# A change to a kernel

A Trainium2 kernel in Tile for eight cores. Each change is traced through the code before it is run; then its result is given, and at the end why.

## The inputs

From the reference program:

~~~python
kernel_name = 'mk_metaformer_d1_conv_nhwc1024_r4_d81d26'
~~~

The reference program's inputs, by name, type and shape, before any split over the cores:

~~~text
x: bfloat16 [1, 64, 32, 256]
L0_conv_pairs: bfloat16 [1, 32, 32, 32]
L0_conv_ln_m_g: bfloat16 [64]
L0_conv_ln_m_b: bfloat16 [64]
L0_conv_ln_p_g: bfloat16 [32]
L0_conv_ln_p_b: bfloat16 [32]
L0_conv_Wq: bfloat16 [64, 64]
L0_conv_Wk: bfloat16 [64, 64]
L0_conv_Wv: bfloat16 [64, 64]
L0_conv_Wg: bfloat16 [64, 64]
L0_conv_bg: bfloat16 [64]
L0_conv_Wb: bfloat16 [32, 8]
L0_conv_Wo: bfloat16 [64, 64]
L0_conv_bo: bfloat16 [64]
L0_ffn_router_w: bfloat16 [256, 8]
L0_ffn_router_b: bfloat16 [8]
L0_ffn_gate_w: bfloat16 [8, 256, 512]
L0_ffn_gate_b: bfloat16 [8, 512]
L0_ffn_up_w: bfloat16 [8, 256, 512]
L0_ffn_up_b: bfloat16 [8, 512]
L0_ffn_down_w: bfloat16 [8, 512, 256]
L0_ffn_down_b: bfloat16 [8, 256]
~~~

## The kernel

This version passes the check below.

~~~python
import numpy as np
import ml_dtypes
from concourse import mybir
import concourse.bass as bass
from concourse.libnrt import PhysicalAddress
from concourse.replica_groups import get_dma_mask_from_physical, logical_to_physical_core_id
F = mybir.dt.float32
B = mybir.dt.bfloat16
H = mybir.dt.float16
ACT = mybir.ActivationFunctionType
ALU = mybir.AluOpType
AX = mybir.AxisListType
G8 = [list(range(8))]
def input_shard_spec():
    return {"x": (None, None, None, ("core_a", "core_b", "hbm"))}
def _consts():
    p = np.arange(128)
    eye = np.eye(128)
    bd64 = (p[:, None] // 64 == p[None, :] // 64).astype(np.float64)
    c1 = eye - bd64 / 64
    j1 = bd64 / 64
    ct = eye - 1.0 / 256
    jn = -np.ones((128, 128)) / 256
    jp = np.ones((128, 128)) / 256
    irep = ((p[:, None] >= 64) & (p[:, None] % 32 == p[None, :] % 32)
            & ((p[:, None] // 32) % 2 == (p[None, :] // 32) % 2)).astype(np.float64)
    onesbd = (p[:, None] // 32 == np.arange(32)[None, :] // 8).astype(np.float64)
    nsel = np.zeros((128, 4, 4, 32))
    for q in range(4):
        for h4 in range(4):
            nsel[q * 4 + h4, q, h4, :] = -1.0
    nsel = nsel.reshape(128, 512)
    wbm = (p[:, None] // 32 == np.arange(32)[None, :] // 8).astype(np.float64)
    lm = nsel
    rm = np.tile(irep, (1, 4))
    chn = np.concatenate([eye, lm, rm], axis=1).astype(np.float16)
    cb = np.concatenate([c1, j1, ct, jn, jp, eye, irep, onesbd, wbm], axis=1)
    offs = {}
    o = 0
    for n, w in (("c1", 128), ("j1", 128), ("ct", 128), ("jn", 128), ("jp", 128), ("eye", 128),
                 ("irep", 128), ("onesbd", 32), ("wbm", 32)):
        offs[n] = (o, w)
        o += w
    pair = (p[:, None] % 64 == p[None, :] % 64) / 256.0
    mk = ((p[:, None] % 32) // 8 == np.arange(4)[None, :]).astype(np.float64)
    mv = (p[:, None] // 32 == np.arange(4)[None, :]) / np.sqrt(8.0)
    ms = (p[:, None] // 64 == np.arange(2)[None, :]).astype(np.float64)
    eps = np.tile(np.array([[1e-6, 1e-5]]), (128, 1))
    cf = np.concatenate([pair, mk, mv, ms, eps], axis=1).astype(np.float32)
    return cb.astype(ml_dtypes.bfloat16), offs, cf, chn
def kernel(tc, ins, outs):
    nc = tc.nc
    x = ins["x"][0]
    I = {k.replace("L0_conv_", "").replace("L0_ffn_", ""): v for k, v in ins.items()}
    out = outs[0][0]
    cbn, offs, cfn, chn = _consts()
    cbd = nc.inline_tensor(cbn, name="cb_const")
    cfd = nc.inline_tensor(cfn, name="cf_const")
    chd = nc.inline_tensor(chn, name="ch_const")
    ET = mybir.EngineType
    with tc.sbuf_pool(name="sb", bufs=1) as sb, tc.sbuf_pool(name="wk", bufs=3) as wk, \
            tc.manual_schedule(engines={ET.PE, ET.Activation, ET.DVE}):
        n_ps = [0]
        pool_a = tc.psum_pool(name="psa", bufs=8)
        psp = pool_a.__enter__()
        BUFS = {"b": 8}
        def bank(shape=(128, 512), dt=F, tag="b"):
            n_ps[0] += 1
            return psp.tile(list(shape), dt, name=f"ps{n_ps[0]}", tag=tag, bufs=BUFS[tag])
        def T(name, shape, dt=B):
            return sb.tile(list(shape), dt, name=name)
        xin = T("xin", [128, 1024])
        xf = x.rearrange("h w l -> h (w l)")
        zz = T("zz", [128, 512])
        nc.vector.memset(zz[:], 0.0)
        nc.sync.dma_start(out=xin[:, 0:1008], in_=bass.AP(xf.tensor, xf.offset, [[16, 2], [1024, 64], [1, 1008]]))
        nc.scalar.preload_act_table_set("natural_log_exp_and_others")
        xv = xin[:].rearrange("p (w l) -> p w l", l=32)[:, :, 0:16]
        cf = T("cf", [128, cfn.shape[1]], F)
        cb = T("cb", [128, cbn.shape[1]])
        prs = T("prs", [128, 8, 32])
        nc.sync.dma_start(out=prs[:].rearrange("p a c -> p (a c)"),
                          in_=I["pairs"][0].rearrange("i (q a) c -> (i q) (a c)", q=4))
        nc.sync.dma_start(out=cb[:], in_=cbd[:, :])
        nc.sync.dma_start(out=cf[:], in_=cfd[:, :])
        vec = T("vec", [128, 4])
        for k, n in enumerate(("ln_m_g", "ln_m_b", "bg")):
            nc.sync.dma_start(out=vec[:, k:k + 1],
                                in_=I[n][:].unsqueeze(0).unsqueeze(2).broadcast_to([2, 64, 1]))
        def C(n):
            o, w = offs[n]
            return cb[:, o:o + w]
        pairm = cf[:, 0:128]
        mk = cf[:, 128:132]
        mv = cf[:, 132:136]
        ms = cf[:, 136:138]
        eps6 = cf[:, 138:139]
        eps5 = cf[:, 139:140]
        def dup(w):
            return w[:, :].unsqueeze(0).broadcast_to([2, 64, 64])
        wall = T("wall", [128, 4, 64])
        wv = T("wv", [128, 64])
        for k, n in enumerate(("Wq", "Wk", "Wg")):
            nc.sync.dma_start(out=wall[:, k, :], in_=dup(I[n]))
        nc.sync.dma_start(out=wv[:], in_=dup(I["Wv"]))
        nc.sync.dma_start(out=wall[:, 3, :], in_=dup(I["Wo"]))
        ch = T("ch", [128, chn.shape[1]], H)
        nc.sync.dma_start(out=ch[:], in_=chd[:, :])
        eyeh = ch[:, 0:128]
        lmh = ch[:, 128:640]
        rmh = ch[:, 640:1152].rearrange("p (b n) -> p b n", b=4)
        pgb = T("pgb", [128, 2, 32])
        nc.gpsimd.dma_start(out=pgb[:, 0, :], in_=I["ln_p_g"][:].unsqueeze(0).broadcast_to([128, 32]))
        nc.gpsimd.dma_start(out=pgb[:, 1, :], in_=I["ln_p_b"][:].unsqueeze(0).broadcast_to([128, 32]))
        wbt = T("wbt", [128, 8])
        nc.gpsimd.dma_start(out=wbt[:], in_=I["Wb"][:, :].unsqueeze(0).broadcast_to([4, 32, 8]))
        bobc = T("bobc", [1, 64])
        nc.sync.dma_start(out=bobc[:], in_=I["bo"][:].unsqueeze(0))
        rb = T("rb", [128, 8])
        nc.sync.dma_start(out=rb[:], in_=I["router_b"][:].unsqueeze(0).broadcast_to([128, 8]))
        rw = T("rw", [128, 2, 8])
        gub = T("gub", [64, 128])
        dbt = T("dbt", [8, 256])
        for s in range(2):
            nc.sync.dma_start(out=rw[:, s, :],
                              in_=I["router_w"].rearrange("(r s p) e -> s r p e", r=8, s=2, p=16)[s])
        nc.sync.dma_start(out=gub[0:32, :], in_=I["gate_b"].rearrange("e (t p) -> (e t) p", p=128))
        nc.sync.dma_start(out=gub[32:64, :], in_=I["up_b"].rearrange("e (t p) -> (e t) p", p=128))
        nc.sync.dma_start(out=dbt[:], in_=I["down_b"][:, :])
        gw, uw, dw = [], [], []
        def load_expert(e, after=None):
            ld = []
            g_ = wk.tile([128, 2, 512], B, name="gw", bufs=8)
            u_ = wk.tile([128, 2, 512], B, name="uw", bufs=8)
            d_ = wk.tile([128, 4, 256], B, name="dw", bufs=8)
            for t_, n in ((g_, "gate_w"), (u_, "up_w")):
                src = I[n][e].rearrange("(r s p) i -> s r p i", r=8, s=2, p=16)
                for s in range(2):
                    ld.append(nc.sync.dma_start(out=t_[:, s, :], in_=src[s]))
            ld.append(nc.sync.dma_start(out=d_[:], in_=I["down_w"][e].rearrange("(t p) d -> p t d", p=128)))
            if after is not None:
                for i in ld:
                    tc.add_manual_dep(i.ins, after, mybir.DependencyInfo(
                        mybir.DependencyClass.Sync, mybir.DependencyReason.DATA), reason="behind the exchange")
            gw.append(g_)
            uw.append(u_)
            dw.append(d_)
        for e in range(5):
            load_expert(e)
        wvm = T("wvm", [128, 4, 2, 2, 4, 8])
        nc.vector.memset(wvm[:], 0.0)
        mx = T("mx", [128, 4, 128], H)
        nc.vector.memset(mx[:], 0.0)
        ya = [T(f"ya{t}", [128, 7, 256]) for t in range(2)]
        for t in range(2):
            nc.vector.memset(ya[t][:], 0.0)
        bias = T("bias", [128, 4, 32], H)
        nc.vector.memset(bias[:], 0.0)
        st = T("st", [128, 2, 32], F)
        sq = T("sq", [128, 32, 16], F)
        sta = T("sta", [128, 8, 64], F)
        nc.scalar.activation(sq[:], xv, ACT.Square)
        nc.vector.tensor_reduce(st[:, 0, :], xv, axis=AX.X, op=ALU.add)
        nc.vector.tensor_reduce(st[:, 1, :], sq[:], axis=AX.X, op=ALU.add)
        with tc.collective(replica_groups=G8, shared_outs=[sta[:]], sems=1, stream="st") as cc:
            (recv,) = cc.sems
            inc = cc.remote_dma_broadcast_einops(sta[:], st[:].rearrange("p a w -> p (a w)"),
                                                 remote_sem=recv, repeat="R p f -> S p R f")
            cc.wait_inc(recv, inc, acquire=[sta[:]])
        wps_ = bank()
        def warm(n, N=512):
            for _ in range(n):
                nc.tensor.matmul(wps_[:, 0:N], lhsT=zz[:, 0:128], rhs=zz[:, 0:N], start=True, stop=True,
                                 skip_group_check=True)
        warm(16)
        xcb = T("xcb", [128, 2, 2, 8, 16])
        for f in range(2):
            nc.scalar.copy(xcb[:, f].rearrange("p b a l -> p a b l"),
                           xv[:, f * 16:f * 16 + 16, :].rearrange("p (a b) l -> p a b l", b=2))
        pst = T("pst", [128, 4, 8], F)
        psq = T("psq", [128, 8, 32], F)
        pxc = T("pxc", [128, 8, 32], F)
        pxn = T("pxn", [128, 8, 32], H)
        nc.vector.tensor_reduce(pst[:, 0, :], prs[:], axis=AX.X, op=ALU.add)
        nc.vector.tensor_scalar_mul(pst[:, 0, :], pst[:, 0, :], 1.0 / 32)
        nc.vector.tensor_tensor(pxc[:], prs[:], pst[:, 0, :].unsqueeze(2).broadcast_to([128, 8, 32]), ALU.subtract)
        nc.scalar.activation(psq[:], pxc[:], ACT.Square)
        nc.vector.tensor_reduce(pst[:, 1, :], psq[:], axis=AX.X, op=ALU.add)
        nc.scalar.activation(pst[:, 2, :], pst[:, 1, :], ACT.Ln, bias=eps5, scale=1.0 / 32)
        nc.scalar.activation(pst[:, 3, :], pst[:, 2, :], ACT.Exp, scale=-0.5)
        nc.gpsimd.tensor_tensor(pxc[:], pxc[:], pst[:, 3, :].unsqueeze(2).broadcast_to([128, 8, 32]), ALU.mult)
        nc.gpsimd.tensor_tensor(pxc[:], pxc[:], pgb[:, 0:1, :].broadcast_to([128, 8, 32]), ALU.mult)
        nc.gpsimd.tensor_tensor(pxn[:], pxc[:], pgb[:, 1:2, :].broadcast_to([128, 8, 32]), ALU.add)
        vecf = T("vecf", [128, 4], F)
        nc.scalar.copy(vecf[:, 0:2], vec[:, 0:2])
        nc.scalar.activation(vecf[:, 2:3], vec[:, 2:3], ACT.Copy, scale=-1.0)
        sts = T("sts", [128, 64], F)
        nc.vector.tensor_reduce(sts[:], sta[:].rearrange("p r f -> p f r"), axis=AX.X, op=ALU.add)
        bdw = T("bdw", [128, 4, 2, 64])
        for s in range(2):
            nc.vector.tensor_scalar(bdw[:, 0:3, s, :], wall[:, 0:3], ms[:, s:s + 1], None, ALU.mult)
        for s in range(2):
            for h4 in range(4):
                nc.vector.tensor_copy(wvm[s * 64:s * 64 + 64, h4, s, :, h4, :],
                                      wv[s * 64:s * 64 + 64].rearrange("p (a h d) -> p a h d", a=2, h=4)[:, :, h4, :])
        mps = bank((128, 64))
        nc.tensor.matmul(mps[:], lhsT=pairm, rhs=sts[:], start=True, stop=True)
        warm(8)
        m2 = T("m2", [128, 32], F)
        var = T("var", [128, 32], F)
        rst = T("rst", [128, 32], F)
        nc.scalar.activation(m2[:], mps[:, 0:32], ACT.Square)
        nc.vector.tensor_sub(var[:], mps[:, 32:64], m2[:])
        nc.scalar.activation(var[:], var[:], ACT.Ln, bias=eps6)
        nc.scalar.activation(rst[:], var[:], ACT.Exp, scale=-0.5)
        xc = T("xc", [128, 32, 16], F)
        xn = T("xn", [128, 32, 16], H)
        nc.vector.tensor_tensor(xc[:], xv, mps[:, 0:32].unsqueeze(2).broadcast_to([128, 32, 16]), ALU.subtract)
        nc.vector.tensor_tensor(xn[:], xc[:], rst[:].unsqueeze(2).broadcast_to([128, 32, 16]), ALU.mult)
        wbb = T("wbb", [128, 4, 8])
        nc.vector.tensor_tensor(wbb[:], wbt[:].unsqueeze(1).broadcast_to([128, 4, 8]),
                                C("wbm").rearrange("p (a h) -> p a h", h=8), ALU.mult)
        xnf = xn[:].rearrange("p w l -> p l w")
        ptp = bank((128, 2, 128), H)
        bps = bank((128, 4, 2, 32))
        vps = bank()
        cps = bank()
        nc.tensor.matmul(cps[:].rearrange("p (l w) -> p l w", w=32), lhsT=C("c1"), rhs=xnf, start=True, stop=True)
        ysq = T("ysq", [128, 512], H)
        nc.scalar.activation(ysq[:], cps[:], ACT.Square)
        for jj in range(2):
            nc.tensor.transpose(ptp[:, jj, :], pxn[:, jj * 4:jj * 4 + 4, :].rearrange("p a c -> p (a c)"), eyeh)
        warm(1)
        nc.tensor.matmul(vps[:], lhsT=C("j1"), rhs=ysq[:], start=True, stop=True)
        ptT = T("ptT", [128, 2, 128], H)
        nc.vector.tensor_copy(ptT[:], ptp[:])
        for q in range(4):
            for jj in range(2):
                nc.tensor.matmul(bps[0:32, q, jj, :],
                                 lhsT=ptT[:, jj, :].rearrange("p (i q) -> p q i", q=4)[:, q, :],
                                 rhs=wbb[:].rearrange("p a h -> p (a h)"), start=True, stop=True)
        bpv = bps[0:32].rearrange("p q j (a h) -> p (q j a) h", h=8)
        for hh in range(2):
            nc.vector.tensor_copy(bias[64 + hh * 32:96 + hh * 32], bpv[:, :, hh * 4:hh * 4 + 4].rearrange("p m h -> p h m"))
        biasf = bias[:].rearrange("p h m -> p (h m)")
        nc.gpsimd.tensor_copy(lmh[64:128].rearrange("p (l f) -> p l f", l=4),
                              biasf[64:128].unsqueeze(1).broadcast_to([64, 4, 128]))
        def BD(k):
            return bdw[:, k].rearrange("p s h -> p (s h)")
        kps, qps = bank(), bank()
        VB = [bank((128, 4, 128)) for _ in range(4)]
        gps = bank()
        def WV(h4):
            return wvm[:, h4].rearrange("p s a h d -> p (s a h d)")
        warm(7)
        rs = T("rs", [128, 512], F)
        nc.scalar.activation(rs[:], vps[:], ACT.Ln, bias=eps5)
        nc.scalar.activation(rs[:], rs[:], ACT.Exp, scale=-0.5)
        y = T("y", [128, 16, 32], H)
        yf = y[:].rearrange("p l w -> p (l w)")
        nc.vector.tensor_tensor(yf, cps[:], rs[:], ALU.mult)
        nc.vector.tensor_scalar(yf, yf, vecf[:, 0:1], vecf[:, 1:2], ALU.mult, ALU.add)
        for k, p_ in ((0, qps), (1, kps), (2, gps)):
            nc.tensor.matmul(p_[:], lhsT=BD(k), rhs=yf, start=True, stop=True)
        qs = T("qs", [128, 16, 32], H)
        kt = T("kt", [128, 16, 32], H)
        kbd = T("kbd", [128, 16, 4, 32], H)
        qbd = T("qbd", [128, 16, 4, 32], H)
        u = T("u", [128, 512], F)
        nc.vector.tensor_copy(qs[:].rearrange("p l n -> p (l n)"), qps[:])
        nc.scalar.copy(kt[:].rearrange("p l n -> p (l n)"), kps[:])
        for g in range(2):
            nc.vector.tensor_scalar(qbd[:, :, g, :], qs[:], mv[:, g:g + 1], None, ALU.mult)
        for g in range(2, 4):
            nc.scalar.activation(qbd[:, :, g, :], qs[:], ACT.Copy, scale=mv[:, g:g + 1])
        for h4 in range(4):
            nc.vector.tensor_scalar(kbd[:, :, h4, :], kt[:], mk[:, h4:h4 + 1], None, ALU.mult)
        vbd = T("vbd", [128, 16, 128], H)
        def v_mm(b):
            for l4 in range(4):
                for h4 in range(4):
                    nc.tensor.matmul(VB[b][h4 * 32:h4 * 32 + 32, l4, :], lhsT=y[:, b * 4 + l4, :], rhs=WV(h4),
                                     start=(l4 == 0), stop=True, skip_group_check=True, tile_position=(0, h4 * 32))
        def v_out(b):
            nc.scalar.copy(vbd[:, b * 4:b * 4 + 4, :], VB[b][:])
        def KB(l):
            return kbd[:, l].rearrange("p h m -> p (h m)")
        def QB(l):
            return qbd[:, l].rearrange("p g n -> p (g n)")
        SB, TB = [None] * 4, [None] * 4
        def s_bias(b):
            SB[b] = bank((128, 4, 128))
            nc.tensor.matmul(SB[b][:], lhsT=C("irep"), rhs=biasf.unsqueeze(1).broadcast_to([128, 4, 128]),
                             start=True, stop=False, skip_group_check=True)
        def s_mm(b):
            for l4 in range(4):
                nc.tensor.matmul(SB[b][:, l4, :], lhsT=QB(b * 4 + l4), rhs=KB(b * 4 + l4),
                                 start=False, stop=True, skip_group_check=True)
        def s_max(b):
            nc.vector.tensor_reduce(mx[:, b, 0:16], SB[b][:].rearrange("p l (h m) -> p (l h) m", m=32), axis=AX.X, op=ALU.max)
        def t_mm(b):
            if TB[b] is None:
                TB[b] = bank((128, 4, 128))
            for l4 in range(4):
                nc.tensor.matmul(TB[b][:, l4, :], lhsT=KB(b * 4 + l4), rhs=QB(b * 4 + l4),
                                 start=(l4 == 0), stop=False, skip_group_check=True)
        E = T("E", [128, 16, 4, 32], H)
        def mx_T(b):
            nc.tensor.transpose(mtp[:, b, :], mx[:, b, :], eyeh)
            nc.vector.tensor_copy(rmh[0:16, b, :], mtp[0:16, b, :])
        def t_exp(b):
            for l4 in range(4):
                nc.tensor.matmul(TB[b][:, l4, :], lhsT=lmh[:, l4 * 128:l4 * 128 + 128],
                                 rhs=rmh[:, b, :], start=False, stop=True, skip_group_check=True)
            nc.scalar.activation(E[:, b * 4:b * 4 + 4].rearrange("p l g n -> p l (g n)"), TB[b][:], ACT.Exp)
        def av(b):
            bk, o = AV[b]
            for g in range(4):
                nc.tensor.matmul(bk[g * 32:g * 32 + 32, 0, o:o + 4, :],
                                 lhsT=C("onesbd"), rhs=E[:, b * 4:b * 4 + 4, g, :], start=True, stop=True,
                                 skip_group_check=True, tile_position=(0, g * 32))
            for l in range(4):
                for g in range(4):
                    nc.tensor.matmul(bk[g * 32:g * 32 + 32, 1, o + l, :],
                                     lhsT=vbd[:, b * 4 + l, g * 32:g * 32 + 32],
                                     rhs=E[:, b * 4 + l, g, :], start=True, stop=True,
                                     skip_group_check=True, tile_position=(0, g * 32))
        for b in range(4):
            v_mm(b)
        for b in range(3):
            s_bias(b)
        for b in range(4):
            v_out(b)
        nc.scalar.activation(u[:], gps[:], ACT.Exp, bias=vecf[:, 2:3], scale=-1.0)
        nc.gpsimd.tensor_scalar(u[:], u[:], 1e18, None, ALU.min)
        for b in range(3):
            s_mm(b)
        s_bias(3)
        s_mm(3)
        TB[0], TB[1], TB[2], TB[3] = [bank((128, 4, 128)) for _ in range(4)]
        mtp = bank((128, 4, 128), H)
        PARTS = ((0, 2), (2, 3), (3, 4))
        avb = [bank((128, 2, 4 * (b1 - b0), 32)) for b0, b1 in PARTS]
        AV = [(avb[0], 0), (avb[0], 4), (avb[1], 0), (avb[2], 0)]
        s_max(0)
        s_max(1)
        mx_T(0)
        s_max(2)
        t_mm(0)
        t_mm(1)
        mx_T(1)
        t_exp(0)
        s_max(3)
        t_mm(2)
        mx_T(2)
        t_exp(1)
        t_mm(3)
        mx_T(3)
        t_exp(2)
        av(0)
        t_exp(3)
        av(1)
        av(2)
        av(3)
        nc.gpsimd.tensor_copy(bdw[:, 3, 0, :], wall[:, 3])
        nc.gpsimd.tensor_copy(bdw[:, 3, 1, :], wall[:, 3])
        nc.vector.memset(bdw[0:64, 3, 1, :], 0.0)
        nc.vector.memset(bdw[64:128, 3, 0, :], 0.0)
        wps = [bank((128, 2, 2, 64)) for _ in range(2)]
        wps_ = bank()
        for f in range(2):
            nc.tensor.matmul(wps[f][:].rearrange("p w s h -> p (w s) h"), lhsT=C("eye")[0:1, 0:1].broadcast_to([1, 128]),
                             rhs=bobc[:].unsqueeze(1).broadcast_to([1, 4, 64]), start=True, stop=False, skip_group_check=True)
        for w4 in range(4):
            nc.tensor.matmul(wps[w4 // 2][:, w4 % 2].rearrange("p s h -> p (s h)"), lhsT=xcb[:, w4 // 2, w4 % 2].rearrange("p w l -> p (w l)"),
                             rhs=C("eye"), start=False, stop=False, skip_group_check=True)
        wc = T("wc", [128, 2, 2, 256], H)
        def centre(a):
            ps_ = bank((128, 2, 256))
            for s in range(2):
                for s2 in range(2):
                    nc.tensor.matmul(ps_[:, s], lhsT=C("ct") if s == s2 else C("jn"), rhs=(gw, uw)[a][0][:, s2, 0:256],
                                     start=(s2 == 0), stop=(s2 == 1))
            return ps_
        wcp = [centre(a) for a in range(2)]
        rden = T("rden", [128, 16, 32], F)
        rl = T("rl", [128, 16, 32], F)
        uv = u[:].rearrange("p (l n) -> p l n", n=32)
        def den(k):
            sl = slice(PARTS[k][0] * 4, PARTS[k][1] * 4)
            nc.vector.scalar_tensor_tensor(rden[:, sl], uv[:, sl], 1.0, avb[k][:, 0], ALU.add, ALU.mult)
        def ln(k):
            sl = slice(PARTS[k][0] * 4, PARTS[k][1] * 4)
            nc.scalar.activation(rl[:, sl], rden[:, sl], ACT.Ln)
        def inv(k):
            sl = slice(PARTS[k][0] * 4, PARTS[k][1] * 4)
            nc.scalar.activation(rl[:, sl], rl[:, sl], ACT.Exp, scale=-1.0)
        den(0)
        den(1)
        ln(0)
        ln(1)
        inv(0)
        inv(1)
        den(2)
        ln(2)
        inv(2)
        at = [T(f"at{f}", [128, 2, 8, 16], H) for f in range(2)]
        x1s = [T(f"x1s{f}", [128, 8, 32], H) for f in range(2)]
        x1r = [T(f"x1r{f}", [128, 8, 2, 16], H) for f in range(2)]
        x1T = T("x1T", [128, 2, 256], H)
        def hv(a, f):
            return a[:, :, f * 16:f * 16 + 16].rearrange("p l (a b) -> p l a b", b=2)
        def mul(k, f):
            sl = slice(PARTS[k][0] * 4, PARTS[k][1] * 4)
            nc.vector.tensor_tensor(at[f][:].rearrange("p b a l -> p l a b")[:, sl], hv(avb[k][:, 1], f),
                                    hv(rl[:, sl], f), ALU.mult)
        for k in range(2):
            for f in range(2):
                mul(k, f)
        for f in range(2):
            mul(2, f)
            for w2 in range(2):
                nc.tensor.matmul(wps[f][:, w2, :, :], lhsT=at[f][:, w2].rearrange("p w l -> p (w l)"),
                                 rhs=bdw[:, 3], start=False, stop=(w2 == 1), skip_group_check=True)
        warm(5)
        for f in range(2):
            cp = nc.vector.tensor_copy if f == 1 else nc.scalar.copy
            for s in range(2):
                cp(x1s[f][:, :, s * 16:s * 16 + 16].rearrange("p S (b h) -> p b S h", h=8),
                   wps[f][:, :, s].rearrange("p w (S h) -> p w S h", S=8))
            with tc.collective(replica_groups=G8, shared_outs=[x1r[f][:]], sems=1, stream=f"a2a{f}") as cc:
                (recv,) = cc.sems
                inc = cc.remote_dma_broadcast_einops(
                    x1r[f][:].rearrange("p a s b -> p a (s b)"), x1s[f][:], remote_sem=recv,
                    rearrange="R (a l) S b -> S (R l) a b", sizes={"a": 8, "l": 16, "b": 32})
                cc.wait_inc(recv, inc, acquire=[x1r[f][:]])
        for a in range(2):
            (nc.scalar.copy if a == 0 else nc.vector.tensor_copy)(wc[:, a], wcp[a][:])
        pool_a.__exit__(None, None, None)
        pool_b = tc.psum_pool(name="psb", bufs=1)
        psp = pool_b.__enter__()
        BUFS = {"b": 5, "y": 3}
        gbp = bank((128, 64), B, "y")
        nc.tensor.transpose(gbp[:], gub[:], C("eye")[0:64, 0:64])
        gbs = T("gbs", [128, 2, 8, 4], F)
        nc.vector.tensor_copy(gbs[:].rearrange("p a e t -> p (a e t)"), gbp[:])
        xT = T("xT", [128, 2, 256], H)
        tsq = T("tsq", [128, 2, 2, 128], H)
        trs = T("trs", [128, 2, 128], F)
        tps = [bank((128, 2, 128)) for f in range(2)]
        tv = [bank((128, 128), F, "y") for f in range(2)]
        GU0 = [None, None]
        def raw(f, a_):
            for a in a_:
                if f == 0:
                    GU0[a] = bank((128, 2, 2, 128))
                for k in range(2):
                    for s in range(2):
                        nc.tensor.matmul(GU0[a][:, k, f].rearrange("p (a b) -> p a b", a=8),
                                         lhsT=wc[:, a, s, k * 128:k * 128 + 128], rhs=x1r[f][:, :, s, :],
                                         start=(s == 0), stop=(s == 1))
        def var(f):
            for s in range(2):
                nc.tensor.matmul(tv[f][:], lhsT=C("jp"), rhs=tsq[:, f, s, :], start=(s == 0), stop=(s == 1))
        for f in range(2):
            for s in range(2):
                for s2 in range(2):
                    nc.tensor.matmul(tps[f][:, s, :].rearrange("p (a b) -> p a b", a=8), lhsT=C("ct") if s == s2 else C("jn"),
                                     rhs=x1r[f][:, :, s2, :], start=(s2 == 0), stop=(s2 == 1))
            gate = nc.scalar.activation(tsq[:, f], tps[f][:], ACT.Square)
            if f == 0:
                raw(0, (0,))
        for e in range(5, 8):
            load_expert(e, gate.ins.name)
        var(0)
        raw(0, (1,))
        var(1)
        raw(1, (0, 1))
        for f in range(2):
            nc.scalar.activation(trs[:, f], tv[f][:], ACT.Ln, bias=eps5)
        for f in range(2):
            nc.scalar.activation(trs[:, f], trs[:, f], ACT.Exp, scale=-0.5)
            nc.vector.tensor_tensor(xT[:].rearrange("p s (h w) -> p s w h", h=8)[:, :, f * 16:f * 16 + 16],
                                    tps[f][:].rearrange("p s (w h) -> p s w h", h=8),
                                    trs[:, f:f + 1, :].broadcast_to([128, 2, 128]).rearrange("p s (w h) -> p s w h", h=8),
                                    ALU.mult)
        nc.scalar.preload_act_table_set("silu_and_others")
        for f in range(2):
            for s in range(2):
                nc.gpsimd.tensor_copy(x1T[:, s].rearrange("p (h w) -> p w h", h=8)[:, f * 16:f * 16 + 16],
                                      x1r[f][:, :, s].rearrange("p a (b h) -> p a b h", h=8))
        acc = T("acc", [128, 2, 256], F)
        PART = ((0, 0, 256), (1, 0, 256))
        yo = [T(f"yo{j}", [128, c1 - c0]) for j, (t, c0, c1) in enumerate(PART)]
        wt = T("wt", [128, 2, 8], F)
        lg = T("lg", [128, 2, 8], F)
        m8 = T("m8", [128, 2, 8], F)
        ge = T("ge", [128, 2, 2, 8], F)
        th = T("th", [128, 2, 4], F)
        wtb = T("wtb", [128, 2, 8])
        wtT = T("wtT", [8, 2, 128])
        def router_logits():
            lps = bank((128, 2, 8), F, "y")
            for t in range(2):
                for s in range(2):
                    nc.tensor.matmul(lps[:, t, :], lhsT=xT[:, s, t * 128:t * 128 + 128], rhs=rw[:, s, :],
                                     start=(s == 0), stop=(s == 1))
            nc.vector.tensor_tensor(lg[:], lps[:], rb[:].unsqueeze(1).broadcast_to([128, 2, 8]), ALU.add)
            for t in range(2):
                nc.vector.max(m8[:, t, :], lg[:, t, :])
            nc.vector.tensor_sub(th[:, :, 0:1], m8[:, :, 0:1], m8[:, :, 1:2])
            for k in range(2):
                nc.vector.tensor_tensor(ge[:, k], lg[:], m8[:, :, k:k + 1].broadcast_to([128, 2, 8]), ALU.is_ge)
        def router_weights():
            nc.scalar.activation(th[:, :, 1:2], th[:, :, 0:1], ACT.Tanh, scale=0.5)
            nc.vector.tensor_scalar(th[:, :, 2:3], th[:, :, 1:2], -0.5, 0.5, ALU.mult, ALU.add)
            nc.vector.tensor_tensor(ge[:, 0], ge[:, 0], th[:, :, 1:2].broadcast_to([128, 2, 8]), ALU.mult)
            nc.vector.tensor_tensor(ge[:, 0], ge[:, 0], th[:, :, 2:3].broadcast_to([128, 2, 8]), ALU.add)
            nc.vector.tensor_tensor(wt[:], ge[:, 0], ge[:, 1], ALU.mult)
            nc.vector.tensor_copy(wtb[:], wt[:])
        def gate_up(e):
            h_ = wk.tile([128, 4, 256], B, name="ht", bufs=8)
            sg = wk.tile([128, 4, 256], B, name="sg")
            for b in range(2):
                early = e == 0 and b == 0
                if early:
                    sc = T("sc", [128, 2, 2, 256], F)
                    for a in range(2):
                        nc.vector.tensor_tensor(sc[:, a], GU0[a][:].rearrange("p k f n -> p k (f n)"),
                                                trs[:].rearrange("p f n -> p (f n)").unsqueeze(1).broadcast_to([128, 2, 256]),
                                                ALU.mult)
                    gp, up = sc[:, 0], sc[:, 1]
                else:
                    gp = bank((128, 2, 256))
                    up = bank((128, 2, 256))
                    def hw(a, f):
                        return a.rearrange("p (h w) -> p h w", h=8)[:, :, f * 16:f * 16 + 16]
                    for f in ((0, 1) if e == 0 else (None,)):
                        for w_, p_ in ((gw, gp), (uw, up)):
                            for k in range(2):
                                it = b * 2 + k
                                for s in range(2):
                                    o_, i_ = p_[:, k, :], xT[:, s, :]
                                    if f is not None:
                                        o_, i_ = hw(o_, f), hw(i_, f)
                                    nc.tensor.matmul(o_, lhsT=w_[e][:, s, it * 128:it * 128 + 128], rhs=i_,
                                                     start=(s == 0), stop=(s == 1))
                for k in range(2):
                    it = b * 2 + k
                    nc.scalar.activation(sg[:, it, :], gp[:, k, :], ACT.Silu, bias=gbs[:, 0, e, it:it + 1])
                    if early:
                        nc.vector.scalar_tensor_tensor(h_[:, it, :].rearrange("p (h w) -> p w h", h=8),
                                                       up[:, k, :].rearrange("p (w h) -> p w h", h=8),
                                                       gbs[:, 1, e, it:it + 1],
                                                       sg[:, it, :].rearrange("p (w h) -> p w h", h=8), ALU.add, ALU.mult)
                    else:
                        nc.vector.scalar_tensor_tensor(h_[:, it, :], up[:, k, :], gbs[:, 1, e, it:it + 1], sg[:, it, :],
                                                       ALU.add, ALU.mult)
                if e == 1:
                    router_logits() if b == 0 else router_weights()
                if e == 3:
                    base_a() if b == 0 else base_b()
            return h_
        def down(e, j):
            t, c0, c1 = PART[j]
            yp = bank((128, c1 - c0), F, "y")
            for it in range(4):
                nc.tensor.matmul(yp[:], lhsT=ht[e][:, it, t * 128:t * 128 + 128], rhs=dw[e][:, it, c0:c1],
                                 start=(it == 0), stop=(it == 3))
            nc.vector.scalar_tensor_tensor(yo[j][:] if e == 7 else acc[:, t, c0:c1], yp[:], wt[:, t, e:e + 1],
                                           acc[:, t, c0:c1], ALU.mult, ALU.add)
        def base_a():
            wtp = bank((8, 2, 128), B, "y")
            for t in range(2):
                nc.tensor.transpose(wtp[:, t, :], wtb[:, t, :], C("eye"))
            nc.scalar.copy(wtT[:], wtp[:])
        def base_b():
            ips = bank((128, 2, 256), F, "y")
            for t in range(2):
                for s in range(2):
                    nc.tensor.matmul(ips[:, t, :].rearrange("p (r s l) -> p s r l", s=2, l=16)[:, s],
                                     lhsT=x1T[:, s, t * 128:t * 128 + 128],
                                     rhs=C("eye").rearrange("p (r l) -> p r l", r=8),
                                     start=(t == 0 and s == 0), stop=False, skip_group_check=True)
            for t in range(2):
                nc.tensor.matmul(ips[:, t, :], lhsT=wtT[:, t, :], rhs=dbt[:], start=False, stop=(t == 1),
                                 skip_group_check=True)
            nc.scalar.copy(acc[:], ips[:])
        ht = []
        for e in range(8):
            ht.append(gate_up(e))
            if e >= 3:
                down(e - 3, 0)
            if e >= 5:
                down(e - 5, 1)
        down(5, 0)
        down(3, 1)
        down(6, 0)
        down(4, 1)
        down(7, 0)
        ov = out.rearrange("(r t q) w c -> t (q w) r c", r=8, t=2)
        def store(j):
            nc.scalar.dma_start(out=ov[j][:, 0:1, :], in_=yo[j][:].unsqueeze(1))
            nc.sync.dma_start(out=ov[j][:, 1:8, :], in_=ya[j][:])
        for e in range(5, 8):
            down(e, 1)
        with tc.collective(replica_groups=G8, shared_outs=[ya[0][:], ya[1][:]], sems=2, stream="out") as cc:
            recv = cc.sems
            for j in range(2):
                for arm in tc.SwitchCoreId([ET.Pool], n=128):
                    r = arm.logical % 8
                    def phys(k):
                        return logical_to_physical_core_id(arm.logical - r + k, arm.node_id_4)
                    if r == 0:
                        total = sum(bin(get_dma_mask_from_physical(phys(k), phys(0))).count("1") for k in range(1, 8))
                        if j == 0:
                            cc.wait_entry_barrier(synchronizes=[ya[0][:], ya[1][:]])
                        cc.wait_inc(recv[j], total, acquire=[ya[j][:]])
                    elif j == 0:
                        to = PhysicalAddress.from_phys(phys(0), node_id=arm.node_id_4)
                        for k in range(2):
                            cc.remote_dma(ya[k][:, r - 1, :], yo[k][:], remote_sem=recv[k], pid=to.pnc,
                                          routing_id=to.rid, dma_engine_mask=get_dma_mask_from_physical(phys(r), phys(0)))
                store(j)
        pool_b.__exit__(None, None, None)
~~~

## The check

Each version is built for the chip and then run in the instruction-level simulator with its race detector on. The run must end, and the outputs must be finite and agree with the reference within bounds. A version can fail by a data race, a semaphore race, a deadlock, NaN or inf, wrong values, a read of memory that it has not written, or a refusal by the build. The simulator fills memory that was never written with NaN and refuses most reads of bytes that still belong to an earlier tile. Tile gives a tile its slot at its first write; tiles of one tag take their slots in the order in which the code first writes them, while other ready work may be reordered; a deadlock over slots is found when the kernel is built.

## Change 1, to the kernel above

~~~diff
--- before.py
+++ after.py
@@ -73,6 +73,8 @@
         xf = x.rearrange("h w l -> h (w l)")
         zz = T("zz", [128, 512])
         nc.vector.memset(zz[:], 0.0)
+        xs = T("xs", [128, 16, 32])
+        nc.sync.dma_start(out=xs[:].rearrange("p w l -> p (w l)"), in_=bass.AP(xf.tensor, xf.offset, [[512, 2], [1024, 64], [1, 512]]))
         nc.sync.dma_start(out=xin[:, 0:1008], in_=bass.AP(xf.tensor, xf.offset, [[16, 2], [1024, 64], [1, 1008]]))
         nc.scalar.preload_act_table_set("natural_log_exp_and_others")
         xv = xin[:].rearrange("p (w l) -> p w l", l=32)[:, :, 0:16]
@@ -156,11 +158,11 @@
             nc.vector.memset(ya[t][:], 0.0)
         bias = T("bias", [128, 4, 32], H)
         nc.vector.memset(bias[:], 0.0)
-        st = T("st", [128, 2, 32], F)
-        sq = T("sq", [128, 32, 16], F)
-        sta = T("sta", [128, 8, 64], F)
-        nc.scalar.activation(sq[:], xv, ACT.Square)
-        nc.vector.tensor_reduce(st[:, 0, :], xv, axis=AX.X, op=ALU.add)
+        st = T("st", [128, 2, 16], F)
+        sq = T("sq", [128, 16, 32], F)
+        sta = T("sta", [128, 8, 32], F)
+        nc.scalar.activation(sq[:], xs[:], ACT.Square)
+        nc.vector.tensor_reduce(st[:, 0, :], xs[:], axis=AX.X, op=ALU.add)
         nc.vector.tensor_reduce(st[:, 1, :], sq[:], axis=AX.X, op=ALU.add)
         with tc.collective(replica_groups=G8, shared_outs=[sta[:]], sems=1, stream="st") as cc:
             (recv,) = cc.sems
@@ -194,17 +196,13 @@
         vecf = T("vecf", [128, 4], F)
         nc.scalar.copy(vecf[:, 0:2], vec[:, 0:2])
         nc.scalar.activation(vecf[:, 2:3], vec[:, 2:3], ACT.Copy, scale=-1.0)
-        sts = T("sts", [128, 64], F)
+        sts = T("sts", [128, 32], F)
         nc.vector.tensor_reduce(sts[:], sta[:].rearrange("p r f -> p f r"), axis=AX.X, op=ALU.add)
-        bdw = T("bdw", [128, 4, 2, 64])
-        for s in range(2):
-            nc.vector.tensor_scalar(bdw[:, 0:3, s, :], wall[:, 0:3], ms[:, s:s + 1], None, ALU.mult)
-        for s in range(2):
-            for h4 in range(4):
-                nc.vector.tensor_copy(wvm[s * 64:s * 64 + 64, h4, s, :, h4, :],
-                                      wv[s * 64:s * 64 + 64].rearrange("p (a h d) -> p a h d", a=2, h=4)[:, :, h4, :])
         mps = bank((128, 64))
-        nc.tensor.matmul(mps[:], lhsT=pairm, rhs=sts[:], start=True, stop=True)
+        for w2 in range(2):
+            nc.tensor.matmul(mps[:].rearrange("p (a s w) -> p s a w", a=2, s=2)[:, w2], lhsT=pairm[w2 * 64:w2 * 64 + 64, :],
+                             rhs=sts[w2 * 64:w2 * 64 + 64, :].rearrange("p (a w) -> p a w", a=2), start=True, stop=True,
+                             skip_group_check=True)
         warm(8)
         m2 = T("m2", [128, 32], F)
         var = T("var", [128, 32], F)
@@ -220,18 +218,36 @@
         wbb = T("wbb", [128, 4, 8])
         nc.vector.tensor_tensor(wbb[:], wbt[:].unsqueeze(1).broadcast_to([128, 4, 8]),
                                 C("wbm").rearrange("p (a h) -> p a h", h=8), ALU.mult)
+        bdq = T("bdq", [128, 3, 2, 64], H)
+        bdw = T("bdw", [128, 2, 64])
+        for s in range(2):
+            nc.vector.tensor_scalar(bdq[:, :, s, :], wall[:, 0:3], ms[:, s:s + 1], vecf[:, 0:1], ALU.mult, ALU.mult)
+        for s in range(2):
+            for h4 in range(4):
+                nc.vector.tensor_copy(wvm[s * 64:s * 64 + 64, h4, s, :, h4, :],
+                                      wv[s * 64:s * 64 + 64].rearrange("p (a h d) -> p a h d", a=2, h=4)[:, :, h4, :])
         xnf = xn[:].rearrange("p w l -> p l w")
         ptp = bank((128, 2, 128), H)
-        bps = bank((128, 4, 2, 32))
-        vps = bank()
-        cps = bank()
-        nc.tensor.matmul(cps[:].rearrange("p (l w) -> p l w", w=32), lhsT=C("c1"), rhs=xnf, start=True, stop=True)
-        ysq = T("ysq", [128, 512], H)
-        nc.scalar.activation(ysq[:], cps[:], ACT.Square)
+        bpf = bank((128, 260))
+        bps = bpf[:, 0:256].rearrange("p (q j a) -> p q j a", q=4, j=2)
+        pbs = bpf[:, 256:259]
+        HL = (slice(0, 8), slice(8, 16))
+        cps = [bank((128, 8, 32)) for _ in HL]
+        vps = [bank((128, 8, 32)) for _ in HL]
+        ysq = T("ysq", [128, 16, 32], H)
+        for k, sl in enumerate(HL):
+            nc.tensor.matmul(cps[k][:], lhsT=C("c1"), rhs=xnf[:, sl], start=True, stop=True)
+            nc.scalar.activation(ysq[:, sl], cps[k][:], ACT.Square)
+        qkb = T("qkb", [128, 3], F)
+        for s in range(2):
+            for k in range(3):
+                nc.tensor.matmul(pbs[s * 64:s * 64 + 64, k:k + 1], lhsT=wall[s * 64:s * 64 + 64, k, :],
+                                 rhs=vec[s * 64:s * 64 + 64, 1:2], start=True, stop=True, skip_group_check=True,
+                                 tile_position=(s * 64, s * 64))
         for jj in range(2):
             nc.tensor.transpose(ptp[:, jj, :], pxn[:, jj * 4:jj * 4 + 4, :].rearrange("p a c -> p (a c)"), eyeh)
-        warm(1)
-        nc.tensor.matmul(vps[:], lhsT=C("j1"), rhs=ysq[:], start=True, stop=True)
+        for k, sl in enumerate(HL):
+            nc.tensor.matmul(vps[k][:], lhsT=C("j1"), rhs=ysq[:, sl], start=True, stop=True)
         ptT = T("ptT", [128, 2, 128], H)
         nc.vector.tensor_copy(ptT[:], ptp[:])
         for q in range(4):
@@ -246,35 +262,44 @@
         nc.gpsimd.tensor_copy(lmh[64:128].rearrange("p (l f) -> p l f", l=4),
                               biasf[64:128].unsqueeze(1).broadcast_to([64, 4, 128]))
         def BD(k):
-            return bdw[:, k].rearrange("p s h -> p (s h)")
-        kps, qps = bank(), bank()
+            return bdq[:, k].rearrange("p s h -> p (s h)")
+        nc.vector.tensor_copy(qkb[:, 0:2], pbs[:, 0:2])
+        nc.vector.tensor_tensor(qkb[:, 2:3], vecf[:, 2:3], pbs[:, 2:3], ALU.subtract)
+        kps, qps = bank((128, 16, 32)), bank((128, 16, 32))
         VB = [bank((128, 4, 128)) for _ in range(4)]
         gps = bank()
         def WV(h4):
             return wvm[:, h4].rearrange("p s a h d -> p (s a h d)")
         warm(7)
-        rs = T("rs", [128, 512], F)
-        nc.scalar.activation(rs[:], vps[:], ACT.Ln, bias=eps5)
-        nc.scalar.activation(rs[:], rs[:], ACT.Exp, scale=-0.5)
+        rs = T("rs", [128, 16, 32], F)
+        y1 = T("y1", [128, 16, 32], H)
         y = T("y", [128, 16, 32], H)
-        yf = y[:].rearrange("p l w -> p (l w)")
-        nc.vector.tensor_tensor(yf, cps[:], rs[:], ALU.mult)
-        nc.vector.tensor_scalar(yf, yf, vecf[:, 0:1], vecf[:, 1:2], ALU.mult, ALU.add)
-        for k, p_ in ((0, qps), (1, kps), (2, gps)):
-            nc.tensor.matmul(p_[:], lhsT=BD(k), rhs=yf, start=True, stop=True)
+        for k, sl in enumerate(HL):
+            nc.scalar.activation(rs[:, sl], vps[k][:], ACT.Ln, bias=eps5)
+        for k, sl in enumerate(HL):
+            nc.scalar.activation(rs[:, sl], rs[:, sl], ACT.Exp, scale=-0.5)
+            nc.vector.tensor_tensor(y1[:, sl], cps[k][:], rs[:, sl], ALU.mult)
+        gpv = gps[:].rearrange("p (l n) -> p l n", n=32)
+        for sl in HL:
+            for k, p_ in ((0, qps), (1, kps)):
+                nc.tensor.matmul(p_[:, sl], lhsT=BD(k), rhs=y1[:, sl], start=True, stop=True, skip_group_check=True)
+        for sl in HL:
+            nc.tensor.matmul(gpv[:, sl], lhsT=BD(2), rhs=y1[:, sl], start=True, stop=True, skip_group_check=True)
+        nc.vector.tensor_scalar(y[:], y1[:], vecf[:, 0:1], vecf[:, 1:2], ALU.mult, ALU.add)
         qs = T("qs", [128, 16, 32], H)
         kt = T("kt", [128, 16, 32], H)
         kbd = T("kbd", [128, 16, 4, 32], H)
         qbd = T("qbd", [128, 16, 4, 32], H)
         u = T("u", [128, 512], F)
-        nc.vector.tensor_copy(qs[:].rearrange("p l n -> p (l n)"), qps[:])
-        nc.scalar.copy(kt[:].rearrange("p l n -> p (l n)"), kps[:])
-        for g in range(2):
-            nc.vector.tensor_scalar(qbd[:, :, g, :], qs[:], mv[:, g:g + 1], None, ALU.mult)
-        for g in range(2, 4):
-            nc.scalar.activation(qbd[:, :, g, :], qs[:], ACT.Copy, scale=mv[:, g:g + 1])
-        for h4 in range(4):
-            nc.vector.tensor_scalar(kbd[:, :, h4, :], kt[:], mk[:, h4:h4 + 1], None, ALU.mult)
+        for sl in HL:
+            nc.vector.tensor_scalar(qs[:, sl], qps[:, sl], qkb[:, 0:1], None, ALU.add)
+            nc.scalar.activation(kt[:, sl], kps[:, sl], ACT.Identity, bias=qkb[:, 1:2])
+            for g in range(2, 4):
+                nc.scalar.activation(qbd[:, sl, g, :], qs[:, sl], ACT.Copy, scale=mv[:, g:g + 1])
+            for g in range(2):
+                nc.vector.tensor_scalar(qbd[:, sl, g, :], qs[:, sl], mv[:, g:g + 1], None, ALU.mult)
+            for h4 in range(4):
+                nc.vector.tensor_scalar(kbd[:, sl, h4, :], kt[:, sl], mk[:, h4:h4 + 1], None, ALU.mult)
         vbd = T("vbd", [128, 16, 128], H)
         def v_mm(b):
             for l4 in range(4):
@@ -331,7 +356,7 @@
             s_bias(b)
         for b in range(4):
             v_out(b)
-        nc.scalar.activation(u[:], gps[:], ACT.Exp, bias=vecf[:, 2:3], scale=-1.0)
+        nc.scalar.activation(u[:], gps[:], ACT.Exp, bias=qkb[:, 2:3], scale=-1.0)
         nc.gpsimd.tensor_scalar(u[:], u[:], 1e18, None, ALU.min)
         for b in range(3):
             s_mm(b)
@@ -362,10 +387,10 @@
         av(1)
         av(2)
         av(3)
-        nc.gpsimd.tensor_copy(bdw[:, 3, 0, :], wall[:, 3])
-        nc.gpsimd.tensor_copy(bdw[:, 3, 1, :], wall[:, 3])
-        nc.vector.memset(bdw[0:64, 3, 1, :], 0.0)
-        nc.vector.memset(bdw[64:128, 3, 0, :], 0.0)
+        nc.gpsimd.tensor_copy(bdw[:, 0, :], wall[:, 3])
+        nc.gpsimd.tensor_copy(bdw[:, 1, :], wall[:, 3])
+        nc.vector.memset(bdw[0:64, 1, :], 0.0)
+        nc.vector.memset(bdw[64:128, 0, :], 0.0)
         wps = [bank((128, 2, 2, 64)) for _ in range(2)]
         wps_ = bank()
         for f in range(2):
@@ -421,7 +446,7 @@
             mul(2, f)
             for w2 in range(2):
                 nc.tensor.matmul(wps[f][:, w2, :, :], lhsT=at[f][:, w2].rearrange("p w l -> p (w l)"),
-                                 rhs=bdw[:, 3], start=False, stop=(w2 == 1), skip_group_check=True)
+                                 rhs=bdw[:], start=False, stop=(w2 == 1), skip_group_check=True)
         warm(5)
         for f in range(2):
             cp = nc.vector.tensor_copy if f == 1 else nc.scalar.copy
~~~

### Trace

1. The diff, hunk by hunk.
   - Hunk 1 adds `xs` [128,16,32] bf16 and a DMA from `x` into it.
   - Hunk 2 shrinks `st` to [128,2,16] and `sta` to [128,8,32], reshapes `sq`, and reads `xs` instead of `xv`.
   - Hunk 3 shrinks `sts` to [128,32] and replaces the single `mps` matmul by two with K=64. It moves the weight blocks away.
   - Hunk 4 adds `bdq` (fp16, scaled by `vecf[:, 0:1]`) and makes `bdw` [128,2,64]. `bps` and a new `pbs` share one bank `bpf`. `cps` and `vps` each become two banks.
   - Hunk 5 adds `qkb`, `y1`, and half-wise q, k and g, with the bias applied at evacuation.
   - Hunks 6, 7 and 8 rename the bias operand of `u` and the indices of `bdw`.

2. Does `xs` hold the right sums? Its source is `[[512, 2], [1024, 64], [1, 512]]`.
   Partition p = 64·s2 + h receives 512 consecutive elements of row h, that is w = 16·s2 to 16·s2+15 with 32 channels each. A row of 32 elements is one w with its 32 channels.
   The old code kept the two halves of the channels on different partitions and let `pairm` add the two. Now the two halves are added along the free axis, and w = 16·s2 + j. All 512 elements are written by the DMA, so nothing is unwritten.

3. Exchange sizes. `st` flattens to 32 floats, and `sta` is [128, R=8, 32], matching `"R p f -> S p R f"`. `sts` reduces over 8 ranks to 32 values, (a=2, w=16). The wait amount `inc` is computed from the call, so no stale constant remains.

4. Indices of the new `mps` writes. The view `"p (a s w) -> p s a w"` with a=2, s=2 gives w=16.
   - For w2=0 the columns are 0-15 and 32-47.
   - For w2=1 they are 16-31 and 48-63.

   Together they cover all 64 columns. `pairm[w2*64:...]` holds 1/256 where p%64 equals m%64, so each output partition gets its h's sum. The means at `mps[:, 0:32]` and the squares at 32:64 are numerically right.

5. How do these two matmuls use the array? The operands are `lhsT=pairm[w2*64:w2*64 + 64, :]` and `rhs=sts[w2*64:w2*64 + 64, :]`, with K=64 and M=128.
   - Trip 0 starts at partition 0, so its row tile is at 0 and its output spans partitions 0-127 of the `mps` bank.
   - Trip 1 starts at partition 64, so its row tile is at 64, with the same 128 output partitions and the same bank.

   The Trainium skill's tensor-engine page says that the row position follows from the operands' start partition, and that matmuls in distinct row groups run concurrently.

6. Is there an order between the two writes of step 5? Both wait on the same `sts` reduction, and no instruction stands between them in the code. There is no reader between them either, so no semaphore of another engine separates them. Both write 32 fp32 columns in all four quadrants.
   The Trainium skill's PSUM page states that two TensorE writes from different row tiles of one tiling mode into one bank and quadrant collide, with an error from 4 fp32 columns up, and that software must separate them. Tile gives two TensorE instructions queue order only, which is not enough across row tiles. Disjoint columns do not help, since the bank is the unit.
   `skip_group_check=True` concerns accumulation groups and adds no order. This suspicion stays open as a bank conflict.

7. Is `start=True` twice in that bank also a problem? The second start clears bits, not data, and neither matmul accumulates. Columns 0-15 and 32-47 keep their values if the writes land. Closed.

8. The `pbs` matmuls. s=0 sits at tile (0,0) and writes partitions 0-63. s=1 sits at (64,64) and writes partitions 64-127, in the same bank `bpf`. The row tiles differ, but so do the quadrants. The skill's measured collision is per bank and quadrant, while the vendor's quoted rule speaks of the whole bank. This is weaker than step 6.
   The operands `wall` and `vec` are both bf16 and loaded by DMA before use.

9. The algebra of the folded affine.
   - `bdq` scales row p by g[p], so `BD(k)`ᵀ·y1 equals W applied to g·y1.
   - `pbs` holds Wᵀb per output channel, so q and k gain `qkb[:, 0:1]` and `qkb[:, 1:2]`.
   - For the gate, exp(−g_raw + bias) needs −bg − Wgᵀb. The line `vecf[:, 2:3], pbs[:, 2:3], ALU.subtract` forms exactly that, with one PSUM input.
   - `y` for v keeps the full affine from `y1`.

   `ACT.Identity` is a cheap function that the skill lists in every table set.

10. PSUM slots, tag "b", 8 banks. First writes run `wps_`, `mps`, `cps0`, `cps1`, `bpf`, `ptp`, `vps0`, `vps1`: exactly 8.
    `qps` and `kps` then need slots. `mps` is released by its reads for `m2`, `var` and `xc`, and `ptp` by the `ptT` copy, all earlier in the program. `gps` and the four VB banks take those of `bpf`, `wps_`, `vps` and `cps`, whose last readers come before the q matmuls or are the `y1` multiplies. SB0-2 follow once `qps`, `kps` or the last `cps` slot is free. No tile waits on a later reader of its own, so no cycle forms.

11. Half-wise evacuation. `qs[:, sl]` reads `qps`, which DVE alone reads, and `kt[:, sl]` reads `kps`, which ACT alone reads. All matmuls into these banks come earlier in the code, and Tile serialises different engines on a bank within a tensor. Per half, DVE's `kbd` waits for ACT's `kt`, and ACT's `qbd` waits for DVE's `qs`, which is issued first. No circular wait arises.

12. The moved `bdw`: `bdw[:, 0, :]` and `bdw[:, 1, :]` are copied, then the off-diagonal halves are zeroed, all before `rhs=bdw[:]`. The bytes are complete.

13. Weighing. Values, shapes, slots and cross-engine waits close. What remains is step 6: two neighbouring row-tile matmuls write one bank over the same quadrants, with nothing but queue order between them, on every schedule. Step 8 is a lesser case of the same kind. The forecast is a PSUM bank conflict reported at the `mps` pair. The remaining doubt is whether the check models concurrency between row tiles of these fp32 matmuls.

Verdict before the run: it fails with a data race (chance of passing: 36 in 100).

### Result

The version failed with a data race.

~~~text
concourse.bass_interp.WorkerRaceCondition: Worker process crashed during simulation: 1 (exit code 1), 2 (exit code 1), 3 (exit code 1), 4 (exit code 1), 5 (exit code 1), 6 (exit code 1), 7 (exit code 1), 8 (exit code 1)
Worker 1 raised bass_rust.PsumBankConflict: PSUM bank conflict (core 0): PE WRITE(ps2_248) and the earlier PE WRITE(ps2_248) both use PSUM bank 7, partitions 0-31, and nothing orders them: the earlier instruction is PE instruction #33 and engine PE is only synchronized with PE instructions through #0. PSUM collision: two Tensor Engine matmuls from different row tiles (stationary operands at SBUF partitions 0 and 64, tiling mode 64x128) write the same PSUM bank quadrant (partitions 0-127 and 0-127) without ordering. The PE array runs different row tiles of one tiling mode concurrently; on trn2  [cut]
Prior Instruction I-249 :  PE Matmult wait:S[DVE_88]>=13 out=[dt.float32@ps2_248_set:[[64, 128], [32, 2], [1, 16]]] in=[dt.float32@sts_246_set:[[32, 64], [1, 32]], dt.float32@cf_112_set:[[140, 64], [1, 128]]] start_tensor_calc=True stop_tensor_calc=True tile_size=(64, 128) tile_position=(0, 0)  layer=timed_kernel
Current Instruction I-250 :  PE Matmult out=[dt.float32@ps2_248_set+16:[[64, 128], [32, 2], [1, 16]]] in=[dt.float32@sts_246_set+2048:[[32, 64], [1, 32]], dt.float32@cf_112_set+8960:[[140, 64], [1, 128]]] start_tensor_calc=True stop_tensor_calc=True tile_size=(64, 128) tile_position=(64, 0)  update:S[PE_88]+=18 layer=timed_kernel
Prior Instruction Traceback:
File "kernel.py", line 203, in kernel
nc.tensor.matmul(mps[:].rearrange("p (a s w) -> p s a w", a=2, s=2)[:, w2], lhsT=pairm[w2 * 64:w2 * 64 + 64, :],
~~~

## Trying a fix

Step 6 found it: I-249 and I-250 are the `mps` matmuls, tile_position (0, 0) and (64, 0), both writing ps2_248, bank 7, partitions 0-127. The message is cut after "on trn2". One shared row tile suffices: K=128, with zeros in each `sts` block's other half.

~~~diff
--- before.py
+++ after.py
@@ -197,10 +197,13 @@
         nc.scalar.copy(vecf[:, 0:2], vec[:, 0:2])
         nc.scalar.activation(vecf[:, 2:3], vec[:, 2:3], ACT.Copy, scale=-1.0)
-        sts = T("sts", [128, 32], F)
-        nc.vector.tensor_reduce(sts[:], sta[:].rearrange("p r f -> p f r"), axis=AX.X, op=ALU.add)
+        sts = T("sts", [128, 2, 32], F)
+        nc.vector.memset(sts[:], 0.0)
+        for s in range(2):
+            nc.vector.tensor_reduce(sts[s * 64:s * 64 + 64, s, :], sta[s * 64:s * 64 + 64].rearrange("p r f -> p f r"),
+                                    axis=AX.X, op=ALU.add)
         mps = bank((128, 64))
         for w2 in range(2):
-            nc.tensor.matmul(mps[:].rearrange("p (a s w) -> p s a w", a=2, s=2)[:, w2], lhsT=pairm[w2 * 64:w2 * 64 + 64, :],
-                             rhs=sts[w2 * 64:w2 * 64 + 64, :].rearrange("p (a w) -> p a w", a=2), start=True, stop=True,
+            nc.tensor.matmul(mps[:].rearrange("p (a s w) -> p s a w", a=2, s=2)[:, w2], lhsT=pairm,
+                             rhs=sts[:, w2, :].rearrange("p (a w) -> p a w", a=2), start=True, stop=True,
                              skip_group_check=True)
         warm(8)
~~~

Both matmuls now use all 128 rows, so queue order suffices. The zero half adds nothing, and the two writes still cover all 64 columns. `sts` grows by 128 bytes per partition, and no PSUM slot is added. The `pbs` pair, at (0, 0) and (64, 64), shares a bank but no quadrant; it should stand. A later conflict or a value error hidden by the early stop is the main remaining risk. Chance of passing: 74 in 100.

The patched version passed the check.

The run confirms that the `mps` pair no longer conflicts and that the rest of the change passes. It proves nothing about a chip, where the patched version was not run. The patch cures the fault: the two K=128 matmuls share one row tile. It replaces the two K=64 row tiles, and it adds a memset and a second reduction on the DVE.

## Why change 1 failed

The deciding rule is in the PSUM page and the message alike: different row tiles of one tiling mode may run at once and must not write one bank and quadrant unordered. Before the change a single K=128 matmul filled `mps`, so there was no second row tile. The fault is real on a chip too: for such a pair the page measures error 1004 from 4 fp32 columns per matmul, and each of these writes 32.

The trace in hindsight. The forecast was right; steps 5 and 6 decided it. Step 1 has a slip without bearing on the result: it puts `qkb` in hunk 5, but the tile is declared in hunk 4 and hunk 5 fills it. The result settles the doubt in step 13: the checker does apply the row-tile rule to these fp32 matmuls. The lesser suspicion of step 8, the `pbs` matmuls at tiles (0, 0) and (64, 64) in one bank but different quadrants, stays unchanged in the patched version, so the checker accepts it; that pass settles nothing about a chip.

To carry over. When a matmul is split by partition range of its operands, check whether the pieces start at different row tiles of one tiling mode yet write the same PSUM bank and quadrant; disjoint columns and neighbouring program order do not separate them.
